# Order in which the resident adjacency tiles are squared and consumed in the three-step linear propagation layer, with the waits that gate its start

A Trainium2 kernel in raw Bass, reviewed for correctness before it was run.

## The reference

~~~python
import numpy as np
import jax
import jax.numpy as jnp
def _softmax(x, axis=-1):
    return jax.nn.softmax(x, axis=axis)
def _gelu(x):
    return jax.nn.gelu(x, approximate=True)
def _silu(x):
    return jax.nn.silu(x)
def _sigmoid(x):
    return jax.nn.sigmoid(x)
def _layernorm(x, axis=-1, eps=1e-05):
    m = jnp.mean(x, axis=axis, keepdims=True)
    v = jnp.var(x, axis=axis, keepdims=True)
    return (x - m) / jnp.sqrt(v + eps)
def _scatter_add(tgt, idx, src, axis=0):
    return tgt.at[idx].add(src)
def _segment_sum(src, seg, n):
    return jax.ops.segment_sum(src, seg, n)
kernel_name = 'mk_adj_preln_d4_adj_r2_1638ee'
def setup_inputs(seed: int=0):
    np.random.seed(seed)
    _w = jnp.asarray
    def _rec_inputs():
        import jax
        import jax.numpy as jnp
        _gk = jax.random.key(seed)
        x = 0.0002141 + 1 * jax.random.normal(jax.random.fold_in(_gk, 1), (3327, 64), jnp.float32)
        _a = jax.random.bernoulli(jax.random.fold_in(_gk, 2), 0.00480914, (3327, 3327))
        _a = jnp.logical_or(_a, jnp.eye(3327, dtype=bool))
        _af = _a.astype(jnp.float32)
        _af = _af * jax.random.uniform(jax.random.fold_in(_gk, 3), (3327, 3327), jnp.float32, 0.05, 1)
        adj = _af
        return (x, adj)
    x, adj = _rec_inputs()
    def _L0_gnn_setup():
        import jax, jax.numpy as jnp
        import numpy as np
        N, D = (6144, 64)
        def _ggc(x, adj, W, wih, whh, bih, bhh):
            m = adj @ (x @ W)
            gi = m @ wih.T + bih
            gh = x @ whh.T + bhh
            i_r, i_z, i_n = jnp.split(gi, 3, axis=-1)
            h_r, h_z, h_n = jnp.split(gh, 3, axis=-1)
            r = jax.nn.sigmoid(i_r + h_r)
            z = jax.nn.sigmoid(i_z + h_z)
            n = jnp.tanh(i_n + r * h_n)
            return (1.0 - z) * n + z * x
        key = jax.random.key(seed)
        ks = jax.random.split(key, 8)
        s = 1.0 / np.sqrt(D)
        return {'x': jax.random.normal(ks[0], (N, D), jnp.float32), 'adj': jax.random.uniform(ks[1], (N, N), jnp.float32), 'W1': jax.random.normal(ks[2], (D, D), jnp.float32) * s, 'wih1': jax.random.normal(ks[3], (3 * D, D), jnp.float32) * s, 'whh1': jax.random.normal(ks[4], (3 * D, D), jnp.float32) * s, 'bih1': jnp.zeros((3 * D,), jnp.float32), 'bhh1': jnp.zeros((3 * D,), jnp.float32), 'W2': jax.random.normal(ks[5], (D, D), jnp.float32) * s, 'wih2': jax.random.normal(ks[6], (3 * D, D), jnp.float32) * s, 'whh2': jax.random.normal(ks[7], (3 * D, D), jnp.float32) * s, 'bih2': jnp.zeros((3 * D,), jnp.float32), 'bhh2': jnp.zeros((3 * D,), jnp.float32)}
    _L0_gnn_all = _L0_gnn_setup()
    _L0_gnn_in = {k: v for k, v in _L0_gnn_all.items() if k in ('W1', 'wih1', 'whh1', 'bih1', 'bhh1', 'W2', 'wih2', 'whh2', 'bih2', 'bhh2')}
    del _L0_gnn_all
    def _L1_gnn_setup():
        import jax, jax.numpy as jnp
        import numpy as np
        N = 2048
        F = 64
        H = 8
        D = 8
        key = jax.random.key(seed)
        k1, k2, k3, k4, k5, k6 = jax.random.split(key, 6)
        X = jax.random.normal(k1, (N, F), dtype=jnp.float32)
        A = (jax.random.uniform(k2, (N, N)) < 0.01).astype(jnp.float32)
        A = jnp.maximum(A, jnp.eye(N, dtype=jnp.float32))
        lim_w = np.sqrt(6.0 / (F + H * D)).astype(np.float32)
        W = jax.random.uniform(k3, (F, H * D), minval=-lim_w, maxval=lim_w, dtype=jnp.float32)
        lim_a = np.sqrt(6.0 / (1 + H * D)).astype(np.float32)
        att_self = jax.random.uniform(k4, (H, D), minval=-lim_a, maxval=lim_a, dtype=jnp.float32)
        att_neigh = jax.random.uniform(k5, (H, D), minval=-lim_a, maxval=lim_a, dtype=jnp.float32)
        bias = jnp.zeros((H, D), dtype=jnp.float32)
        return {'X': X, 'A': A, 'W': W, 'att_self': att_self, 'att_neigh': att_neigh, 'bias': bias}
    _L1_gnn_all = _L1_gnn_setup()
    _L1_gnn_in = {k: v for k, v in _L1_gnn_all.items() if k in ('W', 'att_self', 'att_neigh', 'bias')}
    del _L1_gnn_all
    def _L2_gnn_setup():
        import jax, jax.numpy as jnp
        import numpy as np
        N = 4096
        DIN = 64
        DH = 64
        DOUT = 64
        SPARSITY = 0.01
        key = jax.random.key(seed)
        ks = jax.random.split(key, 9)
        x = jax.random.normal(ks[0], (N, DIN), dtype=jnp.float32)
        A = (jax.random.uniform(ks[1], (N, N)) < SPARSITY).astype(jnp.float32)
        left_weights = jax.random.normal(ks[2], (N, N), dtype=jnp.float32)
        def lin(k, fan_in, fan_out):
            k1, k2 = jax.random.split(k)
            bound = 1.0 / np.sqrt(fan_in)
            W = jax.random.uniform(k1, (fan_out, fan_in), minval=-bound, maxval=bound, dtype=jnp.float32)
            b = jax.random.uniform(k2, (fan_out,), minval=-bound, maxval=bound, dtype=jnp.float32)
            return (W, b)
        W0, b0 = lin(ks[3], DIN, DH)
        W1, b1 = lin(ks[4], DH, DH)
        W2, b2 = lin(ks[5], DH, DOUT)
        return {'x': x, 'A': A, 'left_weights': left_weights, 'W0': W0, 'b0': b0, 'W1': W1, 'b1': b1, 'W2': W2, 'b2': b2}
    _L2_gnn_all = _L2_gnn_setup()
    _L2_gnn_in = {k: v for k, v in _L2_gnn_all.items() if k in ('W0', 'b0', 'W1', 'b1', 'W2', 'b2')}
    del _L2_gnn_all
    def _L3_gnn_setup():
        import jax, jax.numpy as jnp
        import numpy as np
        N, D_IN, D_OUT = (4096, 64, 64)
        MAX_NEIGH = 100
        DECAY = 0.5
        key = jax.random.key(seed)
        k1, k2, k3, k4 = jax.random.split(key, 4)
        stdv = 1.0 / np.sqrt(D_OUT)
        inputs = {'input': jax.random.normal(k1, (N, D_IN), dtype=jnp.float32), 'adj': jax.random.randint(k2, (N, N), 0, 2).astype(jnp.float32), 'weight': jax.random.uniform(k3, (D_IN, D_OUT), minval=-stdv, maxval=stdv, dtype=jnp.float32), 'bias': jax.random.uniform(k4, (D_OUT,), minval=-stdv, maxval=stdv, dtype=jnp.float32)}
        return inputs
    _L3_gnn_all = _L3_gnn_setup()
    _L3_gnn_in = {k: v for k, v in _L3_gnn_all.items() if k in ('weight', 'bias')}
    del _L3_gnn_all
    return {'x': x, 'adj': adj, 'L0_gnn_W1': _L0_gnn_in['W1'], 'L0_gnn_wih1': _L0_gnn_in['wih1'], 'L0_gnn_whh1': _L0_gnn_in['whh1'], 'L0_gnn_bih1': _L0_gnn_in['bih1'], 'L0_gnn_bhh1': _L0_gnn_in['bhh1'], 'L0_gnn_W2': _L0_gnn_in['W2'], 'L0_gnn_wih2': _L0_gnn_in['wih2'], 'L0_gnn_whh2': _L0_gnn_in['whh2'], 'L0_gnn_bih2': _L0_gnn_in['bih2'], 'L0_gnn_bhh2': _L0_gnn_in['bhh2'], 'L1_gnn_W': _L1_gnn_in['W'], 'L1_gnn_att_self': _L1_gnn_in['att_self'], 'L1_gnn_att_neigh': _L1_gnn_in['att_neigh'], 'L1_gnn_bias': _L1_gnn_in['bias'], 'L2_gnn_W0': _L2_gnn_in['W0'], 'L2_gnn_b0': _L2_gnn_in['b0'], 'L2_gnn_W1': _L2_gnn_in['W1'], 'L2_gnn_b1': _L2_gnn_in['b1'], 'L2_gnn_W2': _L2_gnn_in['W2'], 'L2_gnn_b2': _L2_gnn_in['b2'], 'L3_gnn_weight': _L3_gnn_in['weight'], 'L3_gnn_bias': _L3_gnn_in['bias']}
def reference(x, adj, L0_gnn_W1, L0_gnn_wih1, L0_gnn_whh1, L0_gnn_bih1, L0_gnn_bhh1, L0_gnn_W2, L0_gnn_wih2, L0_gnn_whh2, L0_gnn_bih2, L0_gnn_bhh2, L1_gnn_W, L1_gnn_att_self, L1_gnn_att_neigh, L1_gnn_bias, L2_gnn_W0, L2_gnn_b0, L2_gnn_W1, L2_gnn_b1, L2_gnn_W2, L2_gnn_b2, L3_gnn_weight, L3_gnn_bias):
    import jax
    import jax.numpy as jnp
    def _L0_gnn_ref(x, adj, W1, wih1, whh1, bih1, bhh1, W2, wih2, whh2, bih2, bhh2):
        import jax, jax.numpy as jnp
        import numpy as np
        N, D = (6144, 64)
        def _ggc(x, adj, W, wih, whh, bih, bhh):
            m = adj @ (x @ W)
            gi = m @ wih.T + bih
            gh = x @ whh.T + bhh
            i_r, i_z, i_n = jnp.split(gi, 3, axis=-1)
            h_r, h_z, h_n = jnp.split(gh, 3, axis=-1)
            r = jax.nn.sigmoid(i_r + h_r)
            z = jax.nn.sigmoid(i_z + h_z)
            n = jnp.tanh(i_n + r * h_n)
            return (1.0 - z) * n + z * x
        h = jax.nn.relu(_ggc(x, adj, W1, wih1, whh1, bih1, bhh1))
        return jax.nn.relu(_ggc(h, adj, W2, wih2, whh2, bih2, bhh2))
    def _L1_gnn_ref(X, A, W, att_self, att_neigh, bias):
        import jax, jax.numpy as jnp
        import numpy as np
        N = 2048
        F = 64
        H = 8
        D = 8
        feats = (X @ W).reshape(-1, H, D)
        a_self = jnp.einsum('nhd,hd->nh', feats, att_self)
        a_neigh = jnp.einsum('nhd,hd->nh', feats, att_neigh)
        scores = a_self.T[:, :, None] + a_neigh.T[:, None, :]
        scores = jax.nn.leaky_relu(scores, negative_slope=0.2)
        scores = scores + (-10000000000.0 * (1.0 - A))[None, :, :]
        attn = jax.nn.softmax(scores, axis=-1)
        out = jnp.einsum('hij,jhd->ihd', attn, feats)
        out = out + bias[None, :, :]
        out = out.reshape(-1, H * D)
        return jax.nn.relu(out)
    def _L2_gnn_ref(x, A, left_weights, W0, b0, W1, b1, W2, b2):
        import jax, jax.numpy as jnp
        import numpy as np
        N = 4096
        DIN = 64
        DH = 64
        DOUT = 64
        SPARSITY = 0.01
        w = left_weights * A
        for W, b in ((W0, b0), (W1, b1), (W2, b2)):
            x = w @ x
            x = x @ W.T + b
        return x
    def _L3_gnn_ref(input, adj, weight, bias):
        import jax, jax.numpy as jnp
        import numpy as np
        N, D_IN, D_OUT = (4096, 64, 64)
        MAX_NEIGH = 100
        DECAY = 0.5
        support = input @ weight
        mask = (adj != 0).astype(support.dtype)
        rank = jnp.cumsum(mask, axis=1)
        deg = rank[:, -1:]
        k = jnp.minimum(deg, float(MAX_NEIGH))
        pos = rank - (deg - k)
        w = mask * jnp.where(pos > 0, DECAY ** (k - pos), 0.0)
        out = w @ support + bias
        return out
    h = jnp.maximum(_layernorm(x, axis=-1), 0.0)
    x = x + _L0_gnn_ref(h, adj, L0_gnn_W1, L0_gnn_wih1, L0_gnn_whh1, L0_gnn_bih1, L0_gnn_bhh1, L0_gnn_W2, L0_gnn_wih2, L0_gnn_whh2, L0_gnn_bih2, L0_gnn_bhh2)
    h = jnp.maximum(_layernorm(x, axis=-1), 0.0)
    x = x + _L1_gnn_ref(h, adj, L1_gnn_W, L1_gnn_att_self, L1_gnn_att_neigh, L1_gnn_bias)
    h = jnp.maximum(_layernorm(x, axis=-1), 0.0)
    x = x + _L2_gnn_ref(h, adj, adj, L2_gnn_W0, L2_gnn_b0, L2_gnn_W1, L2_gnn_b1, L2_gnn_W2, L2_gnn_b2)
    h = jnp.maximum(_layernorm(x, axis=-1), 0.0)
    x = x + _L3_gnn_ref(h, adj, L3_gnn_weight, L3_gnn_bias)
    return x
_drawn_inputs = setup_inputs
def setup_inputs(seed=0):
    import zlib
    import numpy as np
    out = dict(_drawn_inputs(seed))
    spreads = {'L0_gnn_bih1': (0.0, 0.475),
     'L0_gnn_bhh1': (0.0, 0.8),
     'L0_gnn_bih2': (0.0, 0.449),
     'L0_gnn_bhh2': (0.0, 0.792),
     'L1_gnn_bias': (0.0, 0.1)}
    factors = {'L2_gnn_b1': 4.201, 'L2_gnn_b2': 8.0, 'L3_gnn_bias': 8.0}
    for name, (base, spread) in spreads.items():
        noise = np.random.default_rng([zlib.crc32(name.encode()), seed]).standard_normal(out[name].shape)
        drawn = base * np.exp(spread * noise) if base else spread * noise
        out[name] = jnp.asarray(drawn.astype(out[name].dtype))
    for name, factor in factors.items():
        out[name] = (out[name] * factor).astype(out[name].dtype)
    return out
~~~

## The kernel before

This version passed the check below.

Parts that the change does not touch are left out, as marked.

~~~python
from contextlib import ExitStack
import concourse.bass as bass
from concourse import mybir
F32 = mybir.dt.float32
BF16 = mybir.dt.bfloat16
I32 = mybir.dt.int32
I16 = mybir.dt.int16
ALU = mybir.AluOpType
ACT = mybir.ActivationFunctionType
AX_X = mybir.AxisListType.X
P = 128
N = 3327
D = 64
HEADS = 8
HD = D // HEADS
TILES = (N + P - 1) // P
NP = TILES * P
PAIRS = TILES // 2
W = PAIRS * P
BANKS = 4
CH = W // BANKS
EPS = 1e-5
NEG = -1e10
SLOPE = 0.2
LEAD = 2.0 ** -22
MAX_NEIGH = 100
UP = 2.0 ** 27
PASS = "RRSSSRSSRSSSRSSRSSSRSSRSSS"
RESIDENT = PASS.count("R")
STREAMED = PASS.count("S")
RING = 3
PER_SLOT = STREAMED // RING
assert len(PASS) == TILES and STREAMED % RING == 0
PASS2 = "RRSSRSSRSRSSRSSRSRSSRSSRSS"
STREAMED2 = PASS2.count("S")
RES_OF = {pos: PASS[:pos].count("R") for pos in range(TILES) if PASS[pos] == "R"}
STR_OF = {pos: PASS[:pos].count("S") for pos in range(TILES) if PASS[pos] == "S"}
POS_OF = {q: pos for pos, q in STR_OF.items()}
SLOTS = RESIDENT + RING
AHEAD = 6
RES_TILE = list(range(TILES - 2, TILES - 1 - RESIDENT, -1)) + [TILES - 1]
TILE_AT = [RES_TILE[RES_OF[pos]] if pos in RES_OF else STR_OF[pos] for pos in range(TILES)]
SLOT_OF_TILE = {t: r for r, t in enumerate(RES_TILE)}
assert sorted(TILE_AT) == list(range(TILES))
EXTRA = PASS2.count("R") - RESIDENT
assert len(PASS2) == TILES and EXTRA == 2
_early = RES_TILE + [STREAMED - 2, STREAMED - 1]
_streamed = [t for t in range(TILES) if t not in _early]
ORDER2 = []
for _i, _c in enumerate(PASS2):
    _r = PASS2[:_i].count("R")
    if _c == "R":
        ORDER2.append((_early[_r], _r if _r < RESIDENT else SLOTS + _r - RESIDENT, None))
    else:
        _q = PASS2[:_i].count("S")
        ORDER2.append((_streamed[_q], RESIDENT + _q % RING, _q))
PLACE2 = {q: i for i, (_, _, q) in enumerate(ORDER2) if q is not None}
TILE2 = {q: t for t, _, q in ORDER2 if q is not None}
LAST2 = {r: max(q for q in range(STREAMED2) if q % RING == r) for r in range(RING)}
LOADS2 = [len([q for q in range(STREAMED2) if q % RING == r]) for r in range(RING)]
GRU_SLOTS = 7
W1_SLOT, WT1_SLOT, W2_SLOT, W3_SLOT = 0, 1, 2, 5
LATE_SLOTS = 6
GROUPS = [(8 * g, min(8 * g + 8, TILES)) for g in range(BANKS)]
PIECE = [0, 4, 7, 10, PAIRS]
FOUND = max(PIECE[1], PIECE[2] - PIECE[1]) * P
Q = P // 4
STEPS = "TT0TATa1TSBb2TCc3DdS"
assert STEPS.count("T") == AHEAD
DVE_SQUARES = RESIDENT - STEPS.count("S")
EVAC = {"ht0": "aaaa", "y0": "avav", "y1": "aaaa", "sel": "aaaa", "ht3": "aaaa"}
def propagate(nc, x_nat, adj_t, adj_rows, gru_w, late_w, att_w, gru_b, row_b, out):
    scr_h = nc.dram_tensor("scr_h", [P, W], F32, kind="Internal").ap()
    scr_w = nc.dram_tensor("scr_w", [AHEAD, P, BANKS * 2 * CH], BF16, kind="Internal").ap()
    scr_sum = nc.dram_tensor("scr_sum", [P, NP], BF16, kind="Internal").ap()
    scr_nei = nc.dram_tensor("scr_nei", [HEADS, NP], F32, kind="Internal").ap()
    with ExitStack() as ctx:
        def sb(name, shape, dt=F32):
            return ctx.enter_context(nc.sbuf_tensor(name, shape, dt))
        def sem(name):
            return ctx.enter_context(nc.semaphore(name))
        tiles = sb("tiles", [P, SLOTS + 1, NP])
        x = sb("x", [P, W])
        y_reg = sb("y_reg", [P, 3 * W // 2])
        scratch = sb("scratch", [P, 7 * W // 2])
        wts = sb("wts", [P, 2 * GRU_SLOTS * P])
        att_m = sb("att_m", [P, 4 * HEADS])
        att_wa = sb("att_wa", [P, 4 * HEADS])
        gb = sb("gb", [P, 12])
        gbs = sb("gbs", [P, 6])
        rb = sb("rb", [P, 5 * D])
        ident = sb("ident", [P, P])
        later = sb("later", [P, P], BF16)
        ones = sb("ones", [P, P], BF16)
        onesf = sb("onesf", [P, P])
        st_sum = sb("st_sum", [P, TILES])
        st_var = sb("st_var", [P, TILES])
        st_std = sb("st_std", [P, TILES])
        place = sb("place", [P, 3 * TILES + Q - 3], BF16)
        place_i = sb("place_i", [P, 2 * TILES], I32)
        found = sb("found", [P, 3 * TILES])
# ... lines 102 to 107 left out
        acc = ctx.enter_context(nc.psum_tensor("acc", [P, BANKS, 512], F32))
        wk = ctx.enter_context(nc.psum_tensor("wk", [P, BANKS, 512], F32))
        ring = tiles[:, RESIDENT:SLOTS, :]
        y = y_reg[:, 0:W]
        parts = y_reg[:, :].bitcast(BF16).rearrange("p (c n) -> p c n", c=3)
# ... lines 113 to 116 left out
        spare = scratch[:, 2 * W:3 * W]
        thr = tiles[:, SLOTS, :]
        half_tile = [t.bitcast(BF16) for t in (h_nat, spare)]
        later_sum = [thr[:, i * W:(i + 1) * W].bitcast(BF16) for i in range(2)]
# ... lines 121 to 128 left out
        late_loaded = sem("late_loaded")
        res_loaded = [sem(f"res_loaded{i}") for i in range(RESIDENT)]
        ring_loaded = [sem(f"ring_loaded{i}") for i in range(RING)]
        l3_loaded = [sem(f"l3_loaded{i}") for i in range(SLOTS)]
        built = sem("built")
        bank_done = sem("bank_done")
# ... lines 135 to 138 left out
        tile_done = sem("tile_done")
        centred = sem("centred")
        centred_squared = sem("centred_squared")
        var_ready = sem("var_ready")
        std_ready = sem("std_ready")
        h_ready = sem("h_ready")
        STAGES = ["ht0", "y0", "y1", "nat0", "sel", "att", "ht3", "sup", "nat3"]
# ... lines 146 to 167 left out
        squared = sem("squared")
        res_squared = sem("res_squared")
        res_squared_dve = sem("res_squared_dve")
        extra_loaded = [sem(f"extra_loaded{i}") for i in range(EXTRA)]
        extra_squared = sem("extra_squared")
# ... lines 173 to 180 left out
        lin_ps = sem("lin_ps")
        mask_ready = sem("mask_ready")
        sum_ready = sem("sum_ready")
        count_ps = sem("count_ps")
# ... lines 185 to 195 left out
        def per_tile(t):
            return t.rearrange("p (t d) -> p t d", d=D)
        def slot2(slot):
            return tiles[:, slot, :] if slot <= SLOTS else scratch[:, W:3 * W]
        def slot_of(pos):
            return RES_OF[pos] if pos in RES_OF else RESIDENT + STR_OF[pos] % RING
        def tile_loaded(eng, p, pos):
            if pos in RES_OF:
                eng.wait_ge(res_loaded[RES_OF[pos]], 16)
            else:
                q = STR_OF[pos]
                eng.wait_ge(ring_loaded[q % RING], 16 * (p * PER_SLOT + q // RING + 1))
# ... lines 208 to 214 left out
        def centre(dve, link, n, g, dst):
            c0, c1 = GROUPS[g]
            mean = st_sum[:, c0:c1]
            link(dve.tensor_reduce(mean, per_tile(group_cols(x, g)), AX_X, ALU.add))
            link(dve.tensor_scalar(mean, mean, -1.0 / D, None, ALU.mult))
            dve.tensor_tensor(per_tile(group_cols(dst, g)), per_tile(group_cols(x, g)),
                              mean.unsqueeze(2).to_broadcast([P, c1 - c0, D]), ALU.add).then_inc(centred, 1)
        def squares(act, n, g, src, tmp):
            act.wait_ge(centred, BANKS * n + g + 1)
            act.activation(group_cols(tmp, g), group_cols(src, g), ACT.Square).then_inc(centred_squared, 1)
        def variance(dve, link, n, g, tmp):
            var = st_var[:, GROUPS[g][0]:GROUPS[g][1]]
            dve.wait_ge(centred_squared, BANKS * n + g + 1)
            link(dve.tensor_reduce(var, per_tile(group_cols(tmp, g)), AX_X, ALU.add))
            dve.tensor_scalar(var, var, 1.0 / D, EPS, ALU.mult, ALU.add).then_inc(var_ready, 1)
        def rectify(dve, link, n, g, dst, ready):
            c0, c1 = GROUPS[g]
# ... lines 232 to 237 left out
        def root(act, n, g):
            c0, c1 = GROUPS[g]
            act.wait_ge(var_ready, BANKS * n + g + 1)
            act.activation(st_std[:, c0:c1], st_var[:, c0:c1], ACT.Sqrt).then_inc(std_ready, 1)
        NORM_STEPS = ["c0", "c1", "v0", "c2", "v1", "r0", "c3", "v2", "r1", "v3", "r2", "r3"]
        def bank_out(eng, s, b):
            who = EVAC[s][b]
            eng.wait_ge((by_act if who == "a" else by_dve)[s], EVAC[s][:b + 1].count(who))
        def ahead_tile(q):
            return tiles[:, q, 0:W].bitcast(BF16).rearrange("p (r h n) -> p r h n", r=BANKS, h=2)
        def bank_of_tile(t):
            return (t % PAIRS) // 4
        def chunks_until(k):
            return ((k + 1) * P - 1) // CH + 1
        def gate_banks(l, b):
            return wk if b % 2 == l else acc
        base_steps = [0]
        with nc.Block() as block:
            @block.sync
            def _(sp):
# ... lines 258 to 261 left out
                for p in range(2):
# ... lines 263 to 266 left out
                    for pos in range(TILES):
                        t = TILE_AT[pos]
                        if pos in RES_OF:
                            if p == 0:
                                sp.dma_start(tiles[:, RES_OF[pos], :], adj_t[t * P:(t + 1) * P, :]
                                             ).then_inc(res_loaded[RES_OF[pos]], 16)
                            continue
                        q = STR_OF[pos]
                        before = (p, POS_OF[q - RING]) if q >= RING else (p - 1, POS_OF[q - RING + STREAMED])
                        if before[0] == 0:
                            sp.wait_ge(tile_done, before[1] + 1)
                            sp.wait_ge(dve_max, before[1] + 1)
                        elif before[0] == 1:
                            sp.wait_ge(tile_done, TILES + before[1] + 1)
                            sp.wait_ge(near_done, before[1] + 1)
                        sp.dma_start(ring[:, q % RING, :], adj_t[t * P:(t + 1) * P, :]
                                     ).then_inc(ring_loaded[q % RING], 16)
                for q in range(RING):
                    last = POS_OF[STREAMED - RING + q]
                    sp.wait_ge(tile_done, TILES + last + 1)
                    sp.wait_ge(near_done, last + 1)
# ... lines 288 to 377 left out
            def _(dve):
# ... lines 379 to 418 left out
                for l in range(2):
# ... lines 420 to 431 left out
                    def finish(b):
# ... lines 433 to 437 left out
                        link(dve.tensor_tensor(d_, d_, n_, ALU.add))
                        dve.tensor_scalar(cols, d_, 0.0, None, ALU.max).then_inc(ht_done, 1)
                    for b in range(BANKS):
                        g = gate_banks(l, b)
# ... lines 442 to 477 left out
                dve.wait_ge(tally_ready, 5)
                link(dve.tensor_scalar(tally[:, 2:3], tally[:, 2:3], 1.0, None, ALU.is_gt))
                link(dve.tensor_scalar(tally[:, 3:4], tally[:, 3:4], 0.0, None, ALU.is_lt))
                link(dve.tensor_scalar(tally[:, 4:5], tally[:, 4:5], 0.5, None, ALU.is_gt))
                link(dve.tensor_scalar(tally[:, 5:6], tally[:, 5:6], -0.5, None, ALU.is_lt))
                dve.tensor_reduce(tally[:, 1:2], tally[:, 2:6], AX_X, ALU.add).then_inc(tally_ready, 1)
                dve.wait_ge(tally_ps, 1)
                link(dve.tensor_scalar(verdict[:, 0:1], wk[0:1, 3, 3 * P:3 * P + 1], 1.0, None, ALU.not_equal))
                link(dve.tensor_tensor(verdict[:, 1:2], wk[0:1, 3, 3 * P + 1:3 * P + 2], verdict[:, 0:1], ALU.add))
                dve.tensor_scalar(flag[:, :], verdict[:, 1:2], 1.0, None, ALU.min).then_inc(flag_ready, 1)
                dve.wait_ge(flag_ready, 1)
                base_steps[0] = steps[0]
            @block.tensor
            def _(pe):
                def to_natural(s, slot, k):
                    mm = pe.matmul(in_bank(wk, k), blk(ht, k), wslot(slot), start=True, stop=True)
                    if k % 4 == 3 or k == PAIRS - 1:
                        mm.then_inc(in_psum[s], 1)
# ... lines 496 to 532 left out
                for l in range(2):
                    y_banks = set()
                    for pos in range(TILES):
# ... lines 536 to 545 left out
                        tile_loaded(pe, l, pos)
                        tile_product(pos, y_tile(TILE_AT[pos]), tiles[:, slot_of(pos), :], pos == 0, pos == TILES - 1)
                    if l == 1:
                        find(TILES - 1)
# ... lines 550 to 575 left out
                    for k in range(PAIRS):
                        if k == 0 or chunks_until(k) > chunks_until(k - 1):
                            pe.wait_ge(ht_done, 4 * l + chunks_until(k))
                        if l == 0:
                            to_natural("y1", GRU_SLOTS, k)
                        else:
                            mm = pe.transpose(in_bank(acc, k), blk(ht, k), ident[:, :])
                            if k % 4 == 3 or k == PAIRS - 1:
# ... lines 584 to 601 left out
        with nc.Block() as block:
            @block.sync
            def _(sp):
                for n in range(BANKS * AHEAD):
                    sp.wait_ge(w_ready, n + 1)
                    at = (n % BANKS) * 2 * CH
                    sp.dma_start(scr_w[n // BANKS, :, at:at + 2 * CH], w_ahead[n % 4].rearrange("p h n -> p (h n)")
                                 ).then_inc(w_saved[n % 4], 16)
                sp.wait_ge(sum_ready, AHEAD)
                sp.dma_start(scr_sum, later_sum[AHEAD % 2]).then_inc(sum_saved, 16)
                sp.wait_ge(count_ps, BANKS * AHEAD)
                sp.wait_ge(sum_saved, 16)
                t = _early[RESIDENT]
                sp.dma_start(slot2(SLOTS), adj_t[t * P:(t + 1) * P, :]).then_inc(extra_loaded[0], 16)
                sp.wait_ge(var_ready, 3 * BANKS)
                t = _early[RESIDENT + 1]
                sp.dma_start(slot2(SLOTS + 1), adj_t[t * P:(t + 1) * P, :]).then_inc(extra_loaded[1], 16)
                for saved in w_saved:
                    sp.wait_ge(saved, 16 * AHEAD)
                def stream(l, q):
                    before = PLACE2[q - RING] if q >= RING else PLACE2[LAST2[q]] - TILES
                    sp.wait_ge(tile_done, TILES * l + (2 * TILES + before + 1))
                    t = TILE2[q]
# ... lines 625 to 632 left out
                for q in range(TILES):
                    s = q % SLOTS
                    if q < SLOTS:
                        last = max(i for i, (_, slot, _) in enumerate(ORDER2) if slot == s)
                        sp.wait_ge(tile_done, 4 * TILES + last + 1)
                    elif q < SLOTS + AHEAD:
                        sp.wait_ge(chunk_done, BANKS * AHEAD)
                    else:
                        sp.wait_ge(mask_ready, q - SLOTS + 1)
                    if q < AHEAD:
                        sp.dma_start(tiles[:, s, 0:W].bitcast(BF16), scr_w[q]).then_inc(l3_loaded[s], 16)
                        continue
                    if q == AHEAD:
                        last = max(i for i, (_, slot, _) in enumerate(ORDER2) if slot == SLOTS)
                        sp.wait_ge(tile_done, 4 * TILES + last + 1)
                        sp.dma_start(later_sum[AHEAD % 2], scr_sum).then_inc(sum_back, 16)
                    t = TILES - 1 - q
                    sp.dma_start(tiles[:, s, :], adj_t[t * P:(t + 1) * P, :]).then_inc(l3_loaded[s], 16)
                for half in range(2):
                    sp.wait_ge(x_dve, 2 * half + 2)
# ... lines 653 to 656 left out
            def _(pool):
                pool.wait_ge(h_saved, 16 * BANKS)
                rows = scr_h.rearrange("p (t d) -> (p t) d", d=D)
                for g, (c0, c1) in enumerate(GROUPS):
                    for c in range(c0, c1):
                        pool.indirect_dma_start(ht[:, c * D:(c + 1) * D], None, rows,
                                                bass.IndirectOffsetOnAxis(gather_at[:, c:c + 1], 0)
                                                ).then_inc(gathered[g], 16)
                for g, (c0, c1) in enumerate(GROUPS):
                    pool.wait_ge(gathered[g], 16 * (c1 - c0))
            @block.scalar
            def _(act):
                def out_of(s, ps, dst, b):
                    act.wait_ge(in_psum[s], b + 1)
                    c0, c1 = bank_cols(b)
                    act.copy(dst[:, c0:c1], ps[:, b, 0:c1 - c0]).then_inc(by_act[s], 1)
                def weigh(n, dst):
                    act.wait_ge(count_ps, n + 1)
                    act.activation(dst.bitcast(I16), wk[:, 2 * (n % 2):2 * (n % 2) + 2, 0:CH],
                                   ACT.Relu, scale=-128.0, bias=wbias[:, :]).then_inc(w_ready, 1)
                act.wait_ge(wbias_ready, 1)
                n = i = 0
                for step in STEPS:
                    if step == "T":
                        for _ in range(BANKS):
                            if n >= 4:
                                act.wait_ge(w_saved[n % 4], 16 * (n // 4))
                            weigh(n, w_ahead[n % 4])
                            n += 1
                    elif step in "0123":
                        out_of("sel", acc, ht, int(step))
                    elif step in "ABCD":
                        squares(act, 2, "ABCD".index(step), y, ht)
                        root(act, 2, "ABCD".index(step))
                    elif step == "S":
                        act.wait_ge(mask_ready, TILES - RES_TILE[i])
                        act.activation(tiles[:, i, :], tiles[:, i, :], ACT.Square).then_inc(res_squared, 1)
                        i += 1
                with act.Fori(0, 3) as l:
                    for q in range(STREAMED2):
                        act.wait_ge(ring_loaded[q % RING],
                                    16 * LOADS2[q % RING] * l + 16 * (2 * PER_SLOT + q // RING + 1))
                        act.activation(ring[:, q % RING, :], ring[:, q % RING, :], ACT.Square).then_inc(squared, 1)
                    for b in (0, 2):
                        act.wait_ge(bank_done, 3 * l + (7 + b))
                        act.copy(m_f[:, b * CH:(b + 1) * CH], acc[:, b, 0:CH]).then_inc(pass_act, 1)
                for g in range(BANKS):
                    squares(act, 3, g, h_nat, ht)
                    if g:
                        root(act, 3, g - 1)
                    if g >= 2:
                        out_of("ht3", acc, ht, g - 2)
                def first_part(b):
                    act.wait_ge(in_psum["sup"], b + 1)
                    c0, c1 = bank_cols(b)
                    act.mul(parts[:, 0, c0:c1], acc[:, b, 0:c1 - c0], UP).then_inc(part_ready[0], 1)
                def second_part(b):
                    act.wait_ge(rest_ready, b + 1)
                    c0, c1 = bank_cols(b)
                    act.copy(parts[:, 1, c0:c1], spare[:, c0:c1]).then_inc(part_ready[1], 1)
                act.wait_ge(centred, 4 * BANKS)
                first_part(0)
                root(act, 3, BANKS - 1)
                out_of("ht3", acc, ht, 2)
                first_part(1)
                second_part(0)
                out_of("ht3", acc, ht, 3)
                first_part(2)
                second_part(1)
                first_part(3)
                second_part(2)
                second_part(3)
                for n in range(BANKS * AHEAD, BANKS * TILES):
                    if n >= BANKS * AHEAD + 4:
                        act.wait_ge(chunk_done, n - 3)
                    weigh(n, w_chunk[:, n % 4, :, :])
# ... lines 733 to 736 left out
            def _(dve):
# ... lines 738 to 744 left out
                dve.memset(wbias[:, :], 128.0 * (MAX_NEIGH - 128)).then_inc(wbias_ready, 1)
                def mask(q, src):
                    if q % TILES not in (0, 1, AHEAD, AHEAD + 1):
                        dve.wait_ge(count_ps, BANKS * (q - 1))
                    dve.tensor_scalar(half_tile[q % 2], src, 0.0, None, ALU.not_equal).then_inc(mask_ready, 1)
                def add_mask(q):
                    dve.wait_ge(mask_ready, q + 1)
                    if q:
                        dve.wait_ge(count_ps, BANKS * q)
                        dve.wait_ge(sum_ready, q)
                        dve.tensor_tensor(later_sum[(q + 1) % 2], later_sum[q % 2], half_tile[q % 2], ALU.add
                                          ).then_inc(sum_ready, 1)
                    else:
                        dve.tensor_copy(later_sum[1], half_tile[0]).then_inc(sum_ready, 1)
                dve.wait_ge(h_saved, 16 * BANKS)
                q = 0
                mask(0, tiles[:, SLOT_OF_TILE[TILES - 1], :])
                for step in STEPS:
                    if step == "T":
                        add_mask(q)
                        q += 1
                        if q < AHEAD:
                            mask(q, tiles[:, SLOT_OF_TILE[TILES - 1 - q], :])
                    elif step in "abcd":
                        rectify(dve, link, 2, "abcd".index(step), y, y_ready)
                    elif step in "ABCD":
                        g = "ABCD".index(step)
                        dve.wait_ge(in_psum["att"], g + 1)
                        c0, c1 = bank_cols(g)
                        link(dve.scalar_tensor_tensor(x[:, c0:c1], acc[:, g, 0:c1 - c0], 0.0, x[:, c0:c1],
                                                      ALU.max, ALU.add))
                        centre(dve, link, 2, g, y)
                        variance(dve, link, 2, g, ht)
                for i in range(RESIDENT - DVE_SQUARES, RESIDENT):
                    dve.tensor_tensor(tiles[:, i, :], tiles[:, i, :], tiles[:, i, :], ALU.mult
                                      ).then_inc(res_squared_dve, 1)
                for i in range(EXTRA):
                    dve.wait_ge(extra_loaded[i], 16)
                    dve.tensor_tensor(slot2(SLOTS + i), slot2(SLOTS + i), slot2(SLOTS + i), ALU.mult
                                      ).then_inc(extra_squared, 1)
                with dve.Fori(0, 3) as l:
                    for b in (1, 3):
                        if b == 3:
                            dve.wait_ge(tile_done, TILES * l + 3 * TILES)
                        else:
                            dve.wait_ge(bank_done, 3 * l + (7 + b))
                        dve.tensor_copy(m_f[:, b * CH:(b + 1) * CH], acc[:, b, 0:CH]).then_inc(pass_dve, 1)
                    for b in range(BANKS):
                        c0, c1 = bank_cols(b)
                        dve.wait_ge(lin_ps, BANKS * l + b + 1)
                        dve.tensor_tensor(per_tile(y[:, c0:c1]), per_tile(wk[:, b, 0:c1 - c0]),
                                          rb[:, bass.ds(D * l + D, D)].unsqueeze(1).to_broadcast([P, (c1 - c0) // D, D]),
                                          ALU.add).then_inc(y_ready, 1)
                for step, g in ((v[0], int(v[1])) for v in NORM_STEPS):
                    if step == "c":
                        dve.wait_ge(y_ready, 3 * BANKS + g + 1)
                        link(dve.tensor_tensor(group_cols(x, g), group_cols(x, g), group_cols(y, g), ALU.add))
                        centre(dve, link, 3, g, h_nat)
                    elif step == "v":
                        variance(dve, link, 3, g, ht)
                    else:
                        rectify(dve, link, 3, g, h_nat, h_ready)
                for b in range(BANKS + 1):
                    if b < BANKS:
                        dve.wait_ge(part_ready[0], b + 1)
                        c0, c1 = bank_cols(b)
                        dve.scalar_tensor_tensor(spare[:, c0:c1], acc[:, b, 0:c1 - c0], UP, parts[:, 0, c0:c1],
# ... lines 812 to 819 left out
                dve.wait_ge(sum_back, 16)
                for q in range(AHEAD, TILES):
                    dve.wait_ge(l3_loaded[q % SLOTS], 16 * (q // SLOTS + 1))
                    mask(q, tiles[:, q % SLOTS, :])
                    if q < TILES - 1:
                        add_mask(q)
# ... lines 826 to 834 left out
            def _(pe):
# ... lines 836 to 843 left out
                def counts(n):
                    q, b = n // BANKS, n % BANKS
                    pe.wait_ge(mask_ready, q + 1)
                    if q:
                        pe.wait_ge(sum_ready, q)
                    if n >= 2:
                        pe.wait_ge(w_ready, n - 1)
                    for h in range(2):
                        cols = slice(h * W + b * CH, h * W + (b + 1) * CH)
                        mm = pe.matmul(wk[:, 2 * (n % 2) + h, 0:CH], later[:, :], half_tile[q % 2][:, cols],
                                       start=True, stop=q == 0)
                    if q:
                        for h in range(2):
                            cols = slice(h * W + b * CH, h * W + (b + 1) * CH)
                            mm = pe.matmul(wk[:, 2 * (n % 2) + h, 0:CH], ones[:, :], later_sum[q % 2][:, cols],
                                           start=False, stop=True)
                    mm.then_inc(count_ps, 1)
                n = 0
                for step in STEPS:
                    if step == "T":
                        for _ in range(BANKS):
                            counts(n)
                            n += 1
                    elif step in "0123":
                        g = int(step)
                        pe.wait_ge(gathered[g], 16 * (GROUPS[g][1] - GROUPS[g][0]))
                        transposes("sel", acc, ht, g)
                    elif step in "ABCD":
                        g = "ABCD".index(step)
                        bank_out(pe, "sel", g)
                        for k in range(4 * g, min(4 * g + 4, PAIRS)):
                            pe.matmul(in_bank(acc, k), blk(ht, k), wslot(W1_SLOT), start=True, stop=False)
                            mm = pe.matmul(in_bank(acc, k).rearrange("p (h d) -> p h d", h=2), onesf[0:1, :],
                                           rb[0:1, 0:D].unsqueeze(1).to_broadcast([1, 2, D]), start=False, stop=True)
                        mm.then_inc(in_psum["att"], 1)
                pe.wait_ge(w_ready, BANKS * AHEAD)
                pe.wait_ge(var_ready, 3 * BANKS)
                with pe.Fori(0, 3) as l:
                    y_banks = 0
                    for i, (t, slot, q) in enumerate(ORDER2):
                        if bank_of_tile(t) >= y_banks:
                            y_banks = bank_of_tile(t) + 1
                            pe.wait_ge(y_ready, BANKS * l + y_banks)
                        if q is not None:
                            pe.wait_ge(squared, STREAMED2 * l + q + 1)
                        elif slot >= SLOTS:
                            pe.wait_ge(extra_squared, slot - SLOTS + 1)
                        elif slot < RESIDENT - DVE_SQUARES:
                            pe.wait_ge(res_squared, slot + 1)
                        else:
                            pe.wait_ge(res_squared_dve, slot - (RESIDENT - DVE_SQUARES) + 1)
                        for b in range(BANKS):
                            for h in range(2):
                                mm = pe.matmul(acc[h * D:(h + 1) * D, b, 0:CH], y_tile(t),
                                               slot2(slot)[:, h * W + b * CH:h * W + (b + 1) * CH],
                                               start=i == 0, stop=i == TILES - 1)
                            if i == TILES - 1 and b < BANKS - 1:
                                mm.then_inc(bank_done, 1)
                        mm.then_inc(tile_done, 1)
                    for k in range(PAIRS):
                        if k == 0 or chunks_until(k) > chunks_until(k - 1):
                            c = chunks_until(k) - 1
                            pe.wait_ge(pass_dve if c % 2 else pass_act, 2 * l + (5 + c // 2))
                        mm = pe.matmul(in_bank(wk, k), blk(m_f, k), wts[:, bass.ds(P * l + P * W2_SLOT, P)],
                                       start=True, stop=True)
                        if k % 4 == 3 or k == PAIRS - 1:
                            mm.then_inc(lin_ps, 1)
                for g in range(BANKS):
                    pe.wait_ge(h_ready, 2 * BANKS + g + 1)
                    transposes("ht3", acc, h_nat, g)
                    if g:
                        bank_out(pe, "ht3", g - 1)
                        weighted("sup", acc, ht, wslot(W3_SLOT), g - 1)
                bank_out(pe, "ht3", BANKS - 1)
                weighted("sup", acc, ht, wslot(W3_SLOT), BANKS - 1)
                def product(n):
                    q, b = n // BANKS, n % BANKS
                    if n < BANKS * AHEAD:
                        q = AHEAD - 1 - q
                        if n < BANKS:
                            pe.wait_ge(rest_ready, b + 1)
                        if b == 0:
                            pe.wait_ge(part_ready[2], bank_of_tile(TILES - 1 - q) + 1)
                            pe.wait_ge(l3_loaded[q], 16)
                        w = ahead_tile(q)[:, b]
                    else:
                        pe.wait_ge(w_ready, n + 1)
                        w = w_chunk[:, n % 4]
# ... lines 932 to 936 left out
                for n in range(BANKS * TILES):
                    if n == BANKS * AHEAD:
                        counts(n)
                        counts(n + 1)
                    if BANKS * AHEAD <= n < BANKS * TILES - 2:
                        counts(n + 2)
                    product(n)
                for k in range(PAIRS):
                    if k == 0 or chunks_until(k) > chunks_until(k - 1):
                        c = chunks_until(k) - 1
                        pe.wait_ge(pass_dve if c % 2 else pass_act, 11 + c // 2)
                    mm = pe.transpose(in_bank(wk, k), blk(m_f, k), ident[:, :])
                    if k % 4 == 3 or k == PAIRS - 1:
                        mm.then_inc(in_psum["nat3"], 1)
def full_attention(nc, b, adj_rows, adj_t, scr_h, scr_nei):
# ... lines 952 to 955 left out
    G = len(groups)
    with ExitStack() as ctx:
        def sem(name):
            return ctx.enter_context(nc.semaphore(name))
# ... lines 960 to 1024 left out
        with nc.Block() as block:
# ... lines 1026 to 1051 left out
            def _(dve):
                dve.memset(rz, 0.0).then_inc(head_done, 1)
                with dve.Fori(0, 2) as half:
                    with dve.Fori(0, PAIRS) as k:
# ... lines 1056 to 1058 left out
                        dve.wait_ge(mask_step, 3 * t + 1)
                        dve.tensor_scalar(a_row, a_row, NEG, None, ALU.mult).then_inc(mask_step, 1)
                        dve.wait_ge(mask_step, 3 * t + 2)
                        dve.memset(a_row[:, N:NP], -3e38).then_inc(mask_step, 1)
                        with dve.Fori(0, HEADS) as h:
                            n = t * HEADS + h
                            own = att[:, bass.ds(k * (4 * HEADS) + half * (2 * HEADS) + h, 1)]
                            dve.wait_ge(nei_loaded, 16 * n + 16)
                            dve.tensor_scalar(u, u, own, None, ALU.add).then_inc(score_step, 1)
                            dve.wait_ge(score_step, 4 * n + 1)
                            dve.scalar_tensor_tensor(u, u, SLOPE, u, ALU.mult, ALU.max).then_inc(score_step, 1)
# ... lines 1070 to 1074 left out
                            dve.wait_ge(score_step, 4 * n + 4)
                            dve.tensor_scalar(nmx, mx, -1.0, None, ALU.mult).then_inc(score_ready, 1)
                            for i, (g, m) in enumerate(groups):
                                dve.wait_ge(trans_ps, G * n + i + 1)
# ... lines 1079 to 1083 left out
                            dve.tensor_scalar(out_nat[:, bass.ds(k * P + half * D + h * HD, HD)], acc[:, 0, 0:HD],
                                              rz, None, ALU.mult).then_inc(head_done, 1)
            @block.scalar
            def _(act):
# ... lines 1088 to 1109 left out
def kernel(**inputs):
# ... lines 1111 to 1153 left out
    args = [nc.dram_tensor(k, v.shape, mybir.dt.from_np(v.dtype), kind="ExternalInput").ap() for k, v in arrays.items()]
    out = nc.dram_tensor("out", (P, W), F32, kind="ExternalOutput").ap()
# ... lines 1156 to 1159 left out
~~~

## The change

The third layer multiplies by the element-wise square of the adjacency, and eight of its tiles are already resident in SBUF. The change consumes first the two resident tiles that the last layer's early mask work never reads, so the Scalar engine can square them without waiting for masks. The Vector engine squares the other six in the new order, and the Tensor engine's waits follow the same list. The Tensor engine also starts the layer once the last group is centred instead of once its variance is ready.

~~~diff
--- before.py
+++ after.py
@@ -43,15 +43,17 @@
 SLOT_OF_TILE = {t: r for r, t in enumerate(RES_TILE)}
 assert sorted(TILE_AT) == list(range(TILES))
 EXTRA = PASS2.count("R") - RESIDENT
 assert len(PASS2) == TILES and EXTRA == 2
-_early = RES_TILE + [STREAMED - 2, STREAMED - 1]
+RES_ORDER2 = list(range(AHEAD - 1, RESIDENT - 1)) + list(range(AHEAD - 1)) + [RESIDENT - 1]
+_slots = RES_ORDER2 + [SLOTS, SLOTS + 1]
+_early = [RES_TILE[i] for i in RES_ORDER2] + [STREAMED - 2, STREAMED - 1]
 _streamed = [t for t in range(TILES) if t not in _early]
 ORDER2 = []
 for _i, _c in enumerate(PASS2):
     _r = PASS2[:_i].count("R")
     if _c == "R":
-        ORDER2.append((_early[_r], _r if _r < RESIDENT else SLOTS + _r - RESIDENT, None))
+        ORDER2.append((_early[_r], _slots[_r], None))
     else:
         _q = PASS2[:_i].count("S")
         ORDER2.append((_streamed[_q], RESIDENT + _q % RING, _q))
 PLACE2 = {q: i for i, (_, _, q) in enumerate(ORDER2) if q is not None}
@@ -64,9 +66,9 @@
 GROUPS = [(8 * g, min(8 * g + 8, TILES)) for g in range(BANKS)]
 PIECE = [0, 4, 7, 10, PAIRS]
 FOUND = max(PIECE[1], PIECE[2] - PIECE[1]) * P
 Q = P // 4
-STEPS = "TT0TATa1TSBb2TCc3DdS"
+STEPS = "TT0TATa1TSBb2TC3cDdS"
 assert STEPS.count("T") == AHEAD
 DVE_SQUARES = RESIDENT - STEPS.count("S")
 EVAC = {"ht0": "aaaa", "y0": "avav", "y1": "aaaa", "sel": "aaaa", "ht3": "aaaa"}
 def propagate(nc, x_nat, adj_t, adj_rows, gru_w, late_w, att_w, gru_b, row_b, out):
@@ -688,10 +690,12 @@
                     elif step in "ABCD":
                         squares(act, 2, "ABCD".index(step), y, ht)
                         root(act, 2, "ABCD".index(step))
                     elif step == "S":
-                        act.wait_ge(mask_ready, TILES - RES_TILE[i])
-                        act.activation(tiles[:, i, :], tiles[:, i, :], ACT.Square).then_inc(res_squared, 1)
+                        if TILES - RES_TILE[RES_ORDER2[i]] <= AHEAD:
+                            act.wait_ge(mask_ready, TILES - RES_TILE[RES_ORDER2[i]])
+                        slot = tiles[:, RES_ORDER2[i], :]
+                        act.activation(slot, slot, ACT.Square).then_inc(res_squared, 1)
                         i += 1
                 with act.Fori(0, 3) as l:
                     for q in range(STREAMED2):
                         act.wait_ge(ring_loaded[q % RING],
@@ -774,9 +778,9 @@
                         link(dve.scalar_tensor_tensor(x[:, c0:c1], acc[:, g, 0:c1 - c0], 0.0, x[:, c0:c1],
                                                       ALU.max, ALU.add))
                         centre(dve, link, 2, g, y)
                         variance(dve, link, 2, g, ht)
-                for i in range(RESIDENT - DVE_SQUARES, RESIDENT):
+                for i in RES_ORDER2[RESIDENT - DVE_SQUARES:]:
                     dve.tensor_tensor(tiles[:, i, :], tiles[:, i, :], tiles[:, i, :], ALU.mult
                                       ).then_inc(res_squared_dve, 1)
                 for i in range(EXTRA):
                     dve.wait_ge(extra_loaded[i], 16)
@@ -876,9 +880,9 @@
                             mm = pe.matmul(in_bank(acc, k).rearrange("p (h d) -> p h d", h=2), onesf[0:1, :],
                                            rb[0:1, 0:D].unsqueeze(1).to_broadcast([1, 2, D]), start=False, stop=True)
                         mm.then_inc(in_psum["att"], 1)
                 pe.wait_ge(w_ready, BANKS * AHEAD)
-                pe.wait_ge(var_ready, 3 * BANKS)
+                pe.wait_ge(centred, 3 * BANKS)
                 with pe.Fori(0, 3) as l:
                     y_banks = 0
                     for i, (t, slot, q) in enumerate(ORDER2):
                         if bank_of_tile(t) >= y_banks:
@@ -887,12 +891,12 @@
                         if q is not None:
                             pe.wait_ge(squared, STREAMED2 * l + q + 1)
                         elif slot >= SLOTS:
                             pe.wait_ge(extra_squared, slot - SLOTS + 1)
-                        elif slot < RESIDENT - DVE_SQUARES:
-                            pe.wait_ge(res_squared, slot + 1)
+                        elif RES_ORDER2.index(slot) < RESIDENT - DVE_SQUARES:
+                            pe.wait_ge(res_squared, RES_ORDER2.index(slot) + 1)
                         else:
-                            pe.wait_ge(res_squared_dve, slot - (RESIDENT - DVE_SQUARES) + 1)
+                            pe.wait_ge(res_squared_dve, RES_ORDER2.index(slot) - (RESIDENT - DVE_SQUARES) + 1)
                         for b in range(BANKS):
                             for h in range(2):
                                 mm = pe.matmul(acc[h * D:(h + 1) * D, b, 0:CH], y_tile(t),
                                                slot2(slot)[:, h * W + b * CH:h * W + (b + 1) * CH],
~~~

## The check

The check is the build for the chip, then a run in the instruction-level simulator with its race detector on. The run must end, and the outputs must be finite and agree with the reference within bounds. The ways it can end:

A. it passes
B. a data race: two accesses to the same memory (SBUF, PSUM or DRAM) that nothing orders, a PSUM bank conflict among them
C. a semaphore race: a wait that different increments can meet, or an increment or clear that is not ordered with a wait and can change what the wait sees
D. deadlock or hang: instructions wait on each other for ever, whether the build finds the cycle, the simulator stops, or the run times out
E. NaN or inf turns up in an output or on the way
F. wrong values: finite, but they differ from the reference by more than the check allows
G. a read of memory that was never written or still holds another tile's data, or an access out of bounds
H. the build refuses the kernel: no space, an operand or instruction that the hardware rules do not allow, or a check of the builder such as low-precision accumulation
I. the chip stops the program with an error

## The review, before the run

Constants: TILES=26, RESIDENT=8, RING=3, SLOTS=11, AHEAD=6. `RES_TILE` = [24,23,22,21,20,19,18,25]. `RES_ORDER2` = [5,6,0,1,2,3,4,7], a permutation of the eight slots. `_slots` adds 11 and 12. `_early` becomes [19,18,24,23,22,21,20,25,16,17], so each tile keeps its slot.

**Scalar squares without a mask wait (riskiest).** The masks in this phase cover q=0..5, tiles 25..20, which are slots 7,0,1,2,3,4. `STEPS` has two S, so the Scalar engine squares slots 5 and 6 (tiles 19 and 18). For them `TILES - RES_TILE[...]` is 7 and 8, so the guard skips the wait. No mask reads either slot before its reload. Keeping the wait would have asked for a seventh mask before layer four. The loads and the first layer's reads belong to the previous block. The old Vector squares of these slots relied on the same block boundary.

**Vector squares of slots 0,1,2,3,4,7.** Slots 0 and 1 are new here. Their masks are earlier on the same engine, and `add_mask` waits `mask_ready, q + 1` for every q up to 5 before the squares start. Layer four's early masks therefore still see unsquared data.

**Tensor waits.** `RES_ORDER2.index(slot)` gives 0 and 1 for slots 5 and 6, so `res_squared` is awaited at 1 and 2; two increments exist. Slots 0,1,2,3,4,7 give `res_squared_dve` 1..6, and the Vector loop makes six increments in that order. Slots 11 and 12 take the `slot >= SLOTS` branch first. These squares happen once, and later trips of the Fori reuse them.

**`pe.wait_ge(centred, 3 * BANKS)` (least trusted).** The old wait on `var_ready` also covered group 3's square and variance.
- The product writes `acc`. The last Vector read of `acc` bank 3 is the linked `scalar_tensor_tensor` in step D, before `centre`, whose increment brings `centred` to 4*2+3+1=12. The read has therefore finished.
- Scalar reads of `acc` are covered by `bank_out(pe, "sel", g)`.
- `wk` is still guarded by `w_ready, BANKS * AHEAD`.
- Work still running on group 3 touches `y` group 3, `ht` and statistics. The Tensor engine reads `y` group 3 only after `y_ready` reaches 4.
- The load into scratch keeps its own `var_ready` wait on the sync queue.

**`y_ready` order.** Tiles 19 and 18 lie in bank 1, so the first wait is 4l+2. Tile 24 at position 4 raises it to 4l+3, and tile 25 at position 17 to 4l+4. Streamed tiles 0,1,... between them need no more, and tile 12 comes after position 17. In later trips the Vector engine may write `y` banks 2 and 3 while banks 0 and 1 are read; those columns are disjoint. All `acc` copies were awaited before the last linear matmul. `wk` is not rewritten until after position 17.

**Reuse of slots for layer four.** The sync queue computes `last` from `ORDER2`: slots 0..7 now finish at positions 4,7,9,12,15,0,1,17, with `tile_done` offset 104. Slot 11 stays at position 20. The Tensor engine's prior wait on the squares makes the reload follow them too.

**Stream bookkeeping.** The set in `_early` is unchanged, so `_streamed` is still 0..15. `PLACE2`, `TILE2`, `LOADS2` and the ring waits keep their values. `_early[RESIDENT]` and the next entry are still 16 and 17.

**`STEPS`.** Moving `3` before `c` changes no engine's sequence: only the Vector engine acts on `c`, and only the Scalar and Tensor engines act on `3`. The count of T is still 6.

**Deadlock.** The second S follows `root(act, 2, 3)`, which needs only Vector work. The Vector squares need nothing from the new product. Extra loads depend on counts, the saved sum and variance. No cycle appears.

**PSUM flags and numerics.** `start=i == 0` and `stop=i == TILES - 1` go by position, so each half-bank group opens and closes once. Only the fp32 summation order moves, and which engine squares four of the slots.

The remaining doubt is a use of the old slot order in lines not shown.

Chances: A 93%, B 3%, C 0.5%, D 1%, E 0.3%, F 1.2%, G 0.4%, H 0.5%, I 0.1%.
Forecast: A

## The result

The version passed the check.

## Which parts matter

Each of these was run through the same check:

- the change without its part at lines 692 to 693 (from `act.wait_ge(mask_ready, TILES - RES_TILE[i])`) of the kernel before: failed with a data race ("RaceCondition: Single-core race (core 0) / READ(tiles) without proper synchronization with prior op WRITE(tiles) which is Activation instruction #95, but this READ is only synchronized with Activation instructions through #94. / Prior Instruction I-2682 : ACT Activation wait:S[mask_ready]>=3 out=[dt.float32@tiles_set+3328:[[39936, 128], [1, 3328]]] in=[dt.float32@tiles_set+3328:[[39936, 128], [1, 3328]], 0, 1, 0] func=ActivationFunctionType.Square  update:S[res_squared]++1")
- the change without its part at lines 880 to 894 (from `pe.wait_ge(var_ready, 3 * BANKS)`) of the kernel before: failed with a data race ("RaceCondition: Single-core race (core 0) / READ(tiles) without proper synchronization with prior op WRITE(tiles) which is Activation instruction #95, but this READ is only synchronized with Activation instructions through #94. / Prior Instruction I-2680 : ACT Activation out=[dt.float32@tiles_set+19968:[[39936, 128], [1, 3328]]] in=[dt.float32@tiles_set+19968:[[39936, 128], [1, 3328]], 0, 1, 0] func=ActivationFunctionType.Square  update:S[res_squared]++1")

## Why

The change moves the squares of four resident slots between two engines: slots 0 and 1 go to the Vector engine, slots 5 and 6 to the Scalar engine. It holds because three places were moved together: who squares a slot, which semaphore counts it, and which value the Tensor engine waits for.

**Scalar squares and Tensor waits.** `RES_ORDER2` is [5,6,0,1,2,3,4,7] and `STEPS` holds two S, so the Scalar engine squares slots 5 and 6. `pe.wait_ge(res_squared, RES_ORDER2.index(slot) + 1)` asks for 1 and 2, and two increments exist. The Vector loop `for i in RES_ORDER2[RESIDENT - DVE_SQUARES:]` squares slots 0,1,2,3,4,7, and the Tensor waits on `res_squared_dve` are 1 to 6 in that order.

The run without the Tensor part shows what a slip here costs. The old branch sends slot 6 to `res_squared_dve` with a wait of 6-2+1=5, which does not cover the Scalar square of slot 6. The reported prior write is at `tiles_set+19968`; 19968 is 6*3328, so it is slot 6. The message does not name the reader. In the printed code only the Tensor product reads slot 6 at that stage, apart from the square itself. Slot 6 is the second S, the last entry of `STEPS`, so no later Scalar work in that list orders it indirectly.

The run without the Scalar part leaves the Scalar engine on slots 0 and 1, which the new Vector loop also squares. The reported write waits for `mask_ready` at 3 and lands at `tiles_set+3328`, slot 1, again the second S. Most likely the Vector square of slot 1 is the reader: the Tensor engine has awaited `res_squared` at 2, for slot 6, before it reaches slot 1. By the code, slots 5 and 6 would also stay unsquared in that version; the race is reported first.

**The mask guard.** For slots 5 and 6, `TILES - RES_TILE[RES_ORDER2[i]]` is 7 and 8, above `AHEAD`, so no wait is issued. The masks of this phase cover q=0 to 5 and read slots 7,0,1,2,3,4. Had the wait been kept, the Scalar engine would stop at the first S. The Vector engine would then stop later in code order, in step B, at `dve.wait_ge(centred_squared, BANKS * n + g + 1)`, before the seventh mask that the Scalar engine awaits. That deadlock was not run.

**Masks before squares.** Slots 0 and 1 pass to the Vector engine. `dve.wait_ge(mask_ready, q + 1)` in `add_mask` runs for all six masks before the squares, so the masks read unsquared values.

**The earlier start.** `pe.wait_ge(centred, 3 * BANKS)` waits for 12. Group 3 brings `centred` to 12 in step D, after the linked `scalar_tensor_tensor` that reads bank 3 of `acc`. Group 3 of `y` is still protected by `pe.wait_ge(y_ready, BANKS * l + y_banks)`, which reaches 4 at position 17 of the first trip.

**Slots for layer four.** `last` is computed from `ORDER2`, so the reload waits follow the new positions.

**What stays open.** The second run put back both the `var_ready` wait and the old branch, so it says nothing about the `centred` wait alone; among the runs, only the full pass supports that wait. The Vector loop, the lists at the top and the new `STEPS` were not removed separately. The swap of `c3` to `3c` changes no engine's own sequence by the code, and so looks neutral.

## On a chip

No chip run or timing is shown, so whether the earlier start saves time is open. The Trainium skill's PSUM page says the hardware does not arbitrate accesses by two engines to one bank and quadrant, so the first product into `acc` depends on the `centred` increment coming after the linked Vector read; this rests on that page and the code, with the helper `link` not printed.

## The review in hindsight

The forecast was right. The step that decided it was the count "`RES_ORDER2.index(slot)` gives 0 and 1 for slots 5 and 6, so `res_squared` is awaited at 1 and 2; two increments exist", joined with the matching list of six Vector squares. Both runs with a part left out failed at that mapping, with the second Scalar square as the unordered write.

The review placed least trust in `pe.wait_ge(centred, 3 * BANKS)`. No run isolated that wait; its argument, that the bank 3 read of `acc` is linked before the increment to 12, agrees with the pass.

One thing could have been said more fully. The second S stands last in `STEPS`, and the Tensor engine first awaits `squared` at position 2, after slot 6 at position 1, so `res_squared` is the only thing in the printed code that tells it that the square of slot 6 is done before the product. The review counted the wait correctly but did not say that no other path orders this write. This is an omission, not an error.

## What to carry to other kernels

When work on a set of buffers is divided anew between engines, check producer, semaphore and awaited value buffer by buffer: in both runs above, updating only some of these places gave a data race. Look first at the last item an engine produces before its consumer starts, since earlier items may be ordered by later waits while the last one is not; both reported writes were of the second Scalar square. When a wait is weakened, list the accesses that the old wait covered and, for each one that conflicts with what the waiting engine does next, find the increment that still follows it.
